# A change to a kernel

A Trainium2 kernel in raw Bass for eight cores. Each change is traced through the code before it is run; then its result is given, and at the end why.

## The inputs

From the reference program:

~~~python
kernel_name = 'mk_conv_preact_d2_conv_nchw128_c6f1c3'
~~~

The reference program's inputs, by name, type and shape, before any split over the cores:

~~~text
x: float32 [104, 128, 16, 16]
L0_conv_w_in: float32 [384, 128]
L0_conv_b_in: float32 [384]
L0_conv_w_out: float32 [128, 128]
L0_conv_b_out: float32 [128]
L1_conv_w_down: float32 [128, 128, 9]
L1_conv_w_up: float32 [128, 128, 9]
L1_conv_w_right: float32 [128, 128, 9]
L1_conv_w_left: float32 [128, 128, 9]
~~~

## The kernel

This version passes the check below. Parts that the changes do not touch are left out, as marked.

~~~python
from contextlib import ExitStack
import numpy as np
import concourse.bass as bass
from concourse import mybir
F32 = mybir.dt.float32
F32R = mybir.dt.float32r
ACT = mybir.ActivationFunctionType
ALU = mybir.AluOpType
AX = mybir.AxisListType
IMAGES, C, SIDE = 104, 128, 16
L = SIDE * SIDE
T = 26
B = IMAGES // T
CORES = 8
HEADS = 4
DH = C // HEADS
# ... lines 17 to 19 left out
STEPS = SIDE - 1
# ... lines 21 to 23 left out
PAIRS = TAPS // 2
QT = L // 128
UNITS = HEADS * QT
PARTS = 3 * DH
ROWS = PARTS + 2
# ... lines 29 to 35 stand in the diff
        angles += [(45 * j, -90 + 45 * i) for j in range(8)]
    angles = np.array(angles)
    d = np.abs(angles.reshape(T, 1, 2) - angles.reshape(1, T, 2))
    d = np.sum(np.minimum(d, 360 - d), axis=2)
    near = d == 45
# ... lines 41 to 50 left out
NEAR = neighbours()
ORDER = [25, 18, 19, 0, 10, 20, 11, 21, 12, 3, 13, 4, 2]
OWN = len(ORDER)
assert sorted(ORDER + [opposite(m) for m in ORDER]) == list(range(T))
for _m in range(T):
    assert sorted(opposite(n) for n in NEAR[_m]) == sorted(NEAR[opposite(_m)])
PREP = []
for _m in ORDER:
    PREP += [n for n in [_m] + NEAR[_m] if n not in PREP]
N = len(PREP)
QUERY = [PREP.index(m) for m in ORDER]
KEYS = [[PREP.index(n) for n in NEAR[m]] for m in ORDER]
assert all(len(n) in (3, 4) for n in KEYS)
NEEDS = [max(KEYS[p] + [QUERY[p]]) for p in range(OWN)]
# ... lines 65 to 104 stand in the diff
Y_TABLES = [slice(0, FULL), slice(FULL, OWN)]
Y_STAGE_SLOTS = (97, 99, 101)
FIRST_PAIRS_SLOT = 92
FIRST_ROWS = 4
# ... lines 109 to 125 stand in the diff
def sum_groups(p):
    tiles = range(2 * len(KEYS[p]))
    if p < OWN - 2:
        return [(tiles[0:4], POOL), (tiles[4:], POOL)]
    if p == OWN - 2:
# ... lines 131 to 154 left out
def live(p):
    return 0 <= p < OWN
def scored_at(s):
# ... lines 158 to 160 left out
    last = 2 * len(KEYS[p]) - 1
# ... lines 162 to 167 left out
def values_at(s):
    last = 2 * len(KEYS[OWN - 1]) - 1
# ... lines 170 to 173 left out
def at_least(engine, semaphore, count):
    if count > 0:
        engine.wait_ge(semaphore, count)
def build(nc, x, small, w_sweep, out):
# ... lines 178 to 180 left out
    with ctx:
        def sem(name):
            return ctx.enter_context(nc.semaphore(name))
        def sb(stack, name, shape, dt=F32):
            return stack.enter_context(nc.sbuf_tensor(name, shape, dt))
        cst = sb(ctx, "cst", [128, SMALL])
        minus_unit = sb(ctx, "minus_unit", [128, 128])
        ones = sb(ctx, "ones", [128, DH])
        out_bias = sb(ctx, "out_bias", [128, 1])
        x_all = sb(ctx, "x_all", [128, N, L])
        y_all = sb(ctx, "y_all", [128, OWN, L])
        w_first = sb(ctx, "w_first", [128, TAPS * C])
        stats = sb(ctx, "stats", [128, N, 6])
        stats_y = sb(ctx, "stats_y", [128, OWN, 6])
        work = sb(ctx, "work", [128, 7, N])
        norm = sb(ctx, "norm", [128, 2, N])
        norm_y = sb(ctx, "norm_y", [128, 2, OWN])
        warm = sb(ctx, "warm", [128, 512])
        table_in = sb(ctx, "table_in", [128, 2])
        parts = sb(attention, "parts", [128, PARTS_RING, 4, L], F32R)
        kstack = sb(attention, "kstack", [128, PLACES, HEADS, L], F32R)
        v = sb(attention, "v", [128, PLACES, QT * C])
        probs = sb(attention, "probs", [128, P_RING, HEADS * L])
        sums = sb(attention, "sums", [128, S_RING, HEADS * L])
        qstack = sb(attention, "qstack", [128, Q_RING, HEADS, L], F32R)
# ... lines 206 to 208 left out
        max_rows = sb(attention, "max_rows", [2 * UNITS, 2, 128], F32R)
# ... lines 210 to 216 left out
        before = sb(ctx, "before", [128, 2, 2, HALF * OWN])
# ... lines 218 to 221 left out
        ps_t = [ctx.enter_context(nc.psum_tensor(f"ps_t{i}", [128, 512], F32)) for i in range(2)]
        ps_m = [ctx.enter_context(nc.psum_tensor(f"ps_m{i}", [128, 512], F32)) for i in range(M_RING)]
        ps_o = [ctx.enter_context(nc.psum_tensor(f"ps_o{i}", [128, 512], F32)) for i in range(2)]
        ps_k = ctx.enter_context(nc.psum_tensor("ps_k", [128, 512], F32))
        ps_max = ps_k[0:2 * UNITS, 0:128]
        s_small = [sem(f"constants_loaded{i}") for i in range(2)]
        s_x = [sem(f"x_loaded{i}") for i in range(N)]
# ... lines 229 to 234 left out
        s_link = sem("dve_step")
        s_mean = sem("channel_means_made")
        s_var = sem("channel_variances_made")
        s_veps = sem("group_variance_plus_eps_made")
        s_ob = sem("value_bias_projected")
        s_ob2 = sem("output_bias_made")
        s_avg = sem("group_average_made")
# ... lines 242 to 247 stand in the diff
        s_vp = sem("v_projected")
        s_v = sem("v_copied")
        s_wr = [sem(f"k_parts_written{i}") for i in range(N)]
        s_wq = [sem(f"q_parts_written{i}") for i in range(N)]
        s_ks = [sem(f"keys_stacked{i}") for i in range(N)]
        s_qs = [sem(f"query_stacked{i}") for i in range(Q_RING)]
# ... lines 254 to 258 left out
        s_mc = sem("max_rows_copied")
        s_mk = [sem(f"max_stacked{i}") for i in range(2)]
# ... lines 261 to 282 left out
        s_sum = sem("evens_and_odds_added")
        s_kept = sem("even_positions_kept")
        s_pre = sem("last_column_prepared")
        s_oc = sem("output_column_made")
        s_out = sem("out_stored")
# ... lines 288 to 319 stand in the diff
            return (ps_m + ps_t)[(m - LAST_SCORES) % (M_RING + 2)], m - M_RING - 1 if m >= LAST_SCORES + M_RING else 0
        def last_in(bank_of, bank, j):
            return max([i + 1 for i in range(j) if bank_of(i) is bank], default=0)
        def line(d, at):
            return state[:, at, :, :] if d < 2 else state[:, :, at, :]
# ... lines 325 to 347 left out
        def add_tiles(engine, adder, s):
# ... lines 349 to 352 left out
            if begins:
                at_least(engine, s_d, products)
                first = probs[:, (tile - 1) % P_RING, :]
            else:
                engine.wait_ge(s_add[adder], before)
                first = sums[:, place, :]
            engine.tensor_tensor(sums[:, place, :], first, probs[:, tile % P_RING, :], ALU.add).then_inc(s_add[adder], 1)
        @block.sync
        def _(sp):
            sp.dma_start(x_all[:, 0, :], x[:, 0, :]).then_inc(s_x[0], 16)
            sp.dma_start(x_all[:, 1, :], x[:, 1, :]).then_inc(s_x[1], 16)
            sp.dma_start(x_all[:, 2, :], x[:, 2, :]).then_inc(s_x[2], 16)
            sp.dma_start(x_all[:, 3, :], x[:, 3, :]).then_inc(s_x[3], 16)
            sp.dma_start(cst[:, AVG:SMALL], small[:, AVG:SMALL]).then_inc(s_small[0], 16)
# ... lines 367 to 381 stand in the diff
                            sp.wait_ge(s_t, 2 * units_until(p - Q_RING))
                        for row, first, stop in ((0, 2, 3), (1, 2, 4)):
                            sp.dma_start(stack_rows(qstack, p % Q_RING, row, stop - first),
                                         stacked(QUERY[p], first, stop)).then_inc(s_qs[p % Q_RING], 16)
                for j in range(N):
                    if s != STACK_SLOT[j]:
                        continue
                    sp.wait_ge(s_wr[j], 16)
                    if BEFORE[j] is not None:
                        sp.wait_ge(s_t, 2 * units_until(LAST_USE[BEFORE[j]]))
                    for row, first, stop in ((0, 0, 2), (2, 0, 1)):
# ... lines 393 to 404 stand in the diff
            sp.dma_start(w_later[:, :, :], w_sweep[:, 1:4, :]).then_inc(s_w2, 16)
            for k, (lo, hi) in enumerate(OUT_GROUPS):
                if lo == 0:
                    sp.wait_ge(s_even, number(4 * STEPS))
                    sp.wait_ge(s_odd, 4 * STEPS)
                else:
                    sp.wait_ge(s_oc, 2 * (SIDE - lo))
                sp.dma_start(out[:, lo:hi, :], out_cols[:, lo:hi, :, :].rearrange("c w h i -> c w (h i)")
                             ).then_inc(s_out, 16)
            sp.wait_ge(s_out, 16 * len(OUT_GROUPS))
        @block.gpsimd
        def _(pool):
            pool.memset(ones[:, :], 1.0).then_inc(s_ones, 1)
            for k in range(PLACES):
                pool.wait_ge(s_ones, k + 1)
                pool.memset(kstack[PARTS:ROWS, k, :, :].bitcast(F32), 1.0).then_inc(s_ones, 1)
            pool.wait_ge(s_ones, PLACES + 1)
            def add_pairs(d, first, stop):
                w = taps(d).rearrange("c (k o) -> c k o", o=C)
                nc.gpsimd.tensor_tensor(w_pairs[:, d, first:stop, :], w[:, 2 * first + 1:2 * stop:2, :],
                                        w[:, 2 * first + 2:2 * stop + 1:2, :], ALU.add).then_inc(s_wp, stop - first)
# ... lines 426 to 443 left out
            nc.gpsimd.tensor_tensor(line(3, 0), line(3, 0), y_line(3, 0), ALU.add).then_inc(s_pre, 1)
            for j in range(STEPS):
                at, k = place(3, j), number(3 * STEPS + j)
                pool.wait_ge(s_even, k)
                nc.gpsimd.tensor_tensor(evens(out_cols[:, at, :, :]), by_position(before[:, k % 2, 0, :]),
                                        evens(y_line(3, at)), ALU.add).then_inc(s_oc, 1)
                pool.wait_ge(s_odd, 3 * STEPS + j)
                nc.gpsimd.tensor_tensor(odds(out_cols[:, at, :, :]), odds(line(3, at)),
                                        odds(y_line(3, at)), ALU.add).then_inc(s_oc, 1)
        @block.scalar
        def _(act):
            def square_root(which, images):
                act.wait_ge(s_veps, which + 1)
# ... lines 457 to 469 stand in the diff
                        act.wait_ge(s_t, 2 * n + half + 1)
                        if half == 0 and n >= P_RING:
                            act.wait_ge(s_pv, n - P_RING + 1)
                            user, uses = TILE_FREE[n - P_RING]
                            act.wait_ge(s_d if user == NONE else s_add[user], uses)
                        nc.scalar.activation(probs[:, n % P_RING, 512 * half:512 * half + 512],
                                             score_bank(2 * n + half)[0][:, :], ACT.Exp, scale=SCALE).then_inc(s_e, 1)
                if r == MAX_AT and live(i + 1):
                    p = i + 1
# ... lines 479 to 501 stand in the diff
                    if BEFORE[j] is not None:
                        act.wait_ge(s_pv, units_until(LAST_USE[BEFORE[j]]))
                    nc.scalar.activation(v[:, PLACE[j], :], v_bank(j)[:, 0:QT * C], ACT.Copy).then_inc(s_v, 1)
                if s == 8 * OWN:
                    nc.scalar.activation(table_in[:, 1:2], table_in[:, 0:1], ACT.Sqrt)
            def normalise(i, rows):
                columns = y_all[:, i, :].rearrange("c (h w) -> c h w", w=SIDE)
                nc.scalar.activation(state[:, rows, :, i], columns[:, rows, :], ACT.Identity,
                                     scale=norm_y[:, 0, i:i + 1], bias=norm_y[:, 1, i:i + 1]).then_inc(s_cols, 1)
            square_root(Y_TABLE, Y_TABLES[0])
            parts_stored(act)
            act.wait_ge(s_norm, Y_TABLE + 1)
# ... lines 514 to 516 left out
            act.wait_ge(s_norm, Y_TABLE + 2)
# ... lines 518 to 522 left out
        def _(dve):
            vec = nc.vector
            vec.memset(warm[:, :], 1.0).then_inc(s_warm, 1)
            vec.memset(table_in[:, :], 1.0).then_inc(s_warm, 1)
# ... lines 527 to 532 left out
            def norm_tables(which, stage, images, stat_of, table):
                both, var, veps, root, scratch, t2, r = (work[:, i, images] for i in range(7))
                stat = [stat_of[:, images, k] for k in range(6)]
                scale, bias = table[:, 0, images], table[:, 1, images]
                n = images.stop - images.start
                bank = average_bank(which)
                avg_both, avg_var = bank[:, 0:n], bank[:, 32:32 + n]
                if stage == 0:
                    dve.wait_ge(s_st if which >= Y_TABLE else s_stat, images.stop)
                    vec.tensor_tensor(both, stat[1], stat[4], ALU.add).then_inc(s_mean, 1)
                    vec.tensor_tensor(scratch, stat[2], stat[5], ALU.add)
                    link(vec.tensor_tensor(t2, stat[1], stat[4], ALU.subtract))
                    link(vec.tensor_tensor(t2, t2, t2, ALU.mult))
                    link(vec.scalar_tensor_tensor(var, scratch, 4.0 / L, t2, ALU.mult, ALU.add))
                elif stage == 1:
                    dve.wait_ge(s_avg, 2 * which + 1)
                    link(vec.tensor_tensor(t2, both, avg_both, ALU.subtract))
                    link(vec.tensor_tensor(scratch, t2, t2, ALU.mult))
                    vec.tensor_tensor(var, scratch, var, ALU.add).then_inc(s_var, 1)
                elif stage == 2:
                    dve.wait_ge(s_avg, 2 * which + 2)
                    vec.tensor_scalar(veps, avg_var, 0.25, EPS, ALU.mult, ALU.add).then_inc(s_veps, 1)
                else:
                    dve.wait_ge(s_rt, which + 1)
                    link(vec.reciprocal(r, root))
                    link(vec.scalar_tensor_tensor(scratch, r, -0.5, veps, ALU.mult, ALU.mult))
                    link(vec.tensor_tensor(scratch, scratch, r, ALU.mult))
                    link(vec.scalar_tensor_tensor(scale, scratch, 1.5, r, ALU.add, ALU.mult))
                    vec.scalar_tensor_tensor(bias, avg_both, -0.5, scale, ALU.mult, ALU.mult).then_inc(s_norm, 1)
            def statistics(images):
                for j in images:
                    dve.wait_ge(s_x[x_dma(j)], 16)
                    vec.bn_stats(stats[:, j, :], x_all[:, j, :]).then_inc(s_stat, 1)
            def row_maxima(p, w, half):
                n = len(KEYS[p][2 * half:2 * half + 2])
                m = 2 * (UNITS * p + w) + half
# ... lines 569 to 594 stand in the diff
                if live(q):
                    row_maxima(q, w, 0)
                if live(q):
                    row_maxima(q, w, 1)
                if r == 3 and live(i + 1):
                    p = i + 1
                    dve.wait_ge(s_mr, 2 * UNITS * (p + 1))
                    at_least(dve, s_mt, p - 1)
# ... lines 603 to 608 stand in the diff
                    vec.bn_stats(stats_y[:, p, :], y_all[:, p, :]).then_inc(s_st, 1)
                for half in range(2):
                    p = query_at(s, INVERT_AT[half])
                    if p is not None and not last_query(p):
                        lo = L // 2 * half
# ... lines 614 to 622 left out
                if p is not None and not last_query(p):
                    dve.wait_ge(s_rc, 2 * p + 2)
                    at_least(dve, s_op, p - 1)
                    vec.tensor_tensor(attn[:, p % 2, :], ps_o[p % 2][:, 0:L], recip[:, :], ALU.mult).then_inc(s_n, 1)
                p = query_at(s, Y_AT)
                if p is not None and not last_query(p):
                    dve.wait_ge(s_op, p + 1)
                    dve.wait_ge(s_ob2, 1)
                    vec.scalar_tensor_tensor(y_all[:, p, :], ps_o[p % 2][:, 0:L], out_bias[:, 0:1], x_all[:, QUERY[p], :],
                                             ALU.add, ALU.add).then_inc(s_y, 1)
# ... lines 633 to 662 left out
            for step in range(1, 4 * STEPS + 1):
                d, j = (step - 1) // STEPS, (step - 1) % STEPS + 1
                at, k, last = place(d, j), number(step), step == 4 * STEPS
# ... lines 666 to 686 left out
                vec.tensor_tensor(even_sum[:, :], conv_o[:, 0:HALF * OWN], even_conv[:, :], ALU.add).then_inc(s_es, 1)
# ... lines 688 to 690 left out
                vec.scalar_tensor_tensor(evens(out_cols[:, at, :, :]) if last else by_position(before[:, k % 2, 0, :]),
                                         by_position(even_sum[:, :]), 0.0, evens(line(d, at)),
                                         ALU.max, ALU.add).then_inc(s_even, 1)
                vec.tensor_tensor(odd_rest[:, :], conv_o[:, OWN:(HALF + 1) * OWN], even_conv[:, :], ALU.add).then_inc(s_or, 1)
                dve.wait_ge(s_ps, step)
                dve.wait_ge(s_or, step)
                vec.tensor_tensor(odd_conv[:, :], conv_s, odd_rest[:, :], ALU.subtract).then_inc(s_os, 1)
                dve.wait_ge(s_os, step)
                vec.scalar_tensor_tensor(odds(out_cols[:, at, :, :] if last else line(d, at)), by_position(odd_conv[:, :]), 0.0,
                                         odds(line(d, at)), ALU.max, ALU.add).then_inc(s_odd, 1)
                if not last:
                    dve.wait_ge(s_odd, step)
                    vec.tensor_tensor(by_position(before[:, k % 2, 1, :]), by_position(before[:, k % 2, 0, :]),
                                      odds(line(d, at)), ALU.add).then_inc(s_sum, 1)
        @block.tensor
        def _(pe):
            mm = nc.tensor.matmul
            def group_average(which, k, images):
                n = images.stop - images.start
                pe.wait_ge((s_mean, s_var)[k], which + 1)
                mm(average_bank(which)[:, 32 * k:32 * k + n], cst[:, AVG:AVG + 128], work[:, k, images],
                   start=True, stop=True).then_inc(s_avg, 1)
            def row_scores(p, w, half):
# ... lines 714 to 720 stand in the diff
                              qstack[0:PARTS, p % Q_RING, h, 128 * qt:128 * qt + 128],
                              kstack[0:PARTS, PLACE[j], h, :], start=True, stop=True)
                last.then_inc(s_ms, 1)
            def scores(p, u, half):
                n = UNIT0[p] + u
                j, kt = KEYS[p][u // 2], u % 2
                bank, emptied = score_bank(2 * n + half)
# ... lines 728 to 730 left out
                for k in range(2):
                    last = mm(bank[:, L * k:L * k + L],
                              kstack[0:ROWS, PLACE[j], 2 * half + k, 128 * kt:128 * kt + 128],
                              qstack[0:ROWS, p % Q_RING, 2 * half + k, :], start=True, stop=True)
                last.then_inc(s_t, 1)
            def max_rows_product(p, s):
                pe.wait_ge(s_mp, 2 * (p + 1))
                pe.wait_ge(s_v, last_in(v_bank, ps_k, sum(at < s for at in VALUE_SLOT)))
# ... lines 739 to 743 left out
                mm(ps_max, max_parts[:, p % 2, 0:2 * UNITS], minus_unit[:, :], start=False, stop=True).then_inc(s_mt, 1)
            def row_sums(products):
                for p, at, adder, added, ends in products:
# ... lines 747 to 751 left out
                    for h in range(HEADS):
                        last = mm(ps_o[p % 2][DH * h:DH * h + DH, L:2 * L], ones[:, :], tile[:, L * h:L * h + L],
                                  start=False, stop=ends, skip_group_check=True)
                    last.then_inc(s_d, 1)
            def keep_warm(times, bank):
                for _ in range(times):
                    mm(bank[:, :], warm[:, 0:128], warm[:, :], start=True, stop=True)
# ... lines 759 to 786 stand in the diff
                    if live(q):
                        row_scores(q, w, half)
                for p, u in scored_at(s)[1:]:
                    scores(p, u, 0)
                    scores(p, u, 1)
                row_sums([product for product in SUM_PRODUCTS.get(s, ()) if product[2] == NONE])
                for p, u in values_at(s):
                    if live(p) and u < 2 * len(KEYS[p]):
# ... lines 795 to 801 stand in the diff
                        pe.wait_ge(s_e, 2 * n + 2)
                        for h in range(HEADS):
                            last = mm(ps_o[p % 2][DH * h:DH * h + DH, 0:L],
                                      v[:, PLACE[j], C * kt + DH * h:C * kt + DH * h + DH],
                                      probs[:, n % P_RING, L * h:L * h + L],
                                      start=(u == 0), stop=(u == 2 * len(KEYS[p]) - 1), skip_group_check=True)
                        last.then_inc(s_pv, 1)
# ... lines 809 to 814 stand in the diff
                if p is not None and not last_query(p):
                    pe.wait_ge(s_n, p + 1)
                    mm(ps_o[p % 2][:, 0:L], cst[:, W_O:W_O + 128], attn[:, p % 2, :],
                       start=True, stop=True).then_inc(s_op, 1)
                if s in VALUE_SLOT:
# ... lines 820 to 850 stand in the diff
                pe.wait_ge(s_n, OWN + half)
                mm(ps_t[half][:, 0:L // 2], cst[:, W_O:W_O + 128], attn[:, (OWN - 1) % 2, L // 2 * half:L // 2 * (half + 1)],
                   start=True, stop=True).then_inc(s_op, 1)
            keep_warm(WARM_LAST[1], ps_m[0])
# ... lines 855 to 858 left out
            for step in range(1, 4 * STEPS + 1):
# ... lines 860 to 883 left out
                for i in range(TAPS // 2 + 1):
                    tap_at, shift = (i + 1) % (PAIRS + 1), (i + 1) % (PAIRS + 1) - PAIRS // 2
                    lo, hi = max(0, -shift), HALF - max(0, shift)
                    last = strips(by_position(conv_e)[:, lo:hi, :], tap(2 * tap_at), line_evens[:, lo + shift:hi + shift, :],
# ... lines 888 to 891 left out
                for i in range(PAIRS):
# ... lines 893 to 898 left out
                    last = strips(conv_o[:, lo:hi, :], tap(2 * i + 1), line_odds[:, lo + shift:hi + shift, :],
                                  i == 0, i == PAIRS - 1)
                last.then_inc(s_po, 1)
# ... lines 902 to 904 left out
def core_images(core):
    sample, half = divmod(core, 2)
    return [sample * T + (opposite(m) if half else m) for m in PREP]
def kernel(x, L0_conv_w_in, L0_conv_b_in, L0_conv_w_out, L0_conv_b_out,
# ... lines 909 to 912 left out
    average = np.kron(np.eye(C // GROUP, dtype=np.float32), np.full((GROUP, GROUP), 1.0 / GROUP, np.float32))
    by_channel = np.arange(C).reshape(HEADS, DH).T.reshape(C)
    orders = [by_channel, by_channel, np.arange(C)]
    b_in = np.asarray(L0_conv_b_in).reshape(3, C)
    small = np.concatenate(
# ... lines 918 to 924 stand in the diff
    images = np.asarray(x).reshape(IMAGES, C, L)
    maps = [{"x_dram": np.ascontiguousarray(images[core_images(core)].transpose(1, 0, 2)),
             "small_dram": small, "sweep_dram": sweeps} for core in range(CORES)]
    nc = _bacc.Bacc("TRN2", target_bir_lowering=False, num_devices=CORES)
    args = [nc.dram_tensor(name, a.shape, F32, kind="ExternalInput").ap() for name, a in maps[0].items()]
# ... lines 930 to 933 left out
    for core in range(CORES):
# ... lines 935 to 939 left out
~~~

## The check

Each version is built for the chip and then run in the instruction-level simulator with its race detector on. The run must end, and the outputs must be finite and agree with the reference within bounds. A version can fail by a data race, a semaphore race, a deadlock, NaN or inf, wrong values, a read of memory that it has not written, or a refusal by the build. The simulator fills memory that was never written with NaN and refuses most reads of bytes that still belong to an earlier tile.

## Change 1, to the kernel above

~~~diff
--- before.py
+++ after.py
@@ -29,7 +29,8 @@
 EPS = 1e-5
 W_Q, W_K, W_V, W_O, AVG, IDENT, BIAS = 0, 128, 256, 384, 512, 640, 768
 B_Q, B_K, B_V, B_O = BIAS, BIAS + 1, BIAS + 2, BIAS + 3
-SMALL = BIAS + 4
+STACK_BIAS = BIAS + 4
+SMALL = STACK_BIAS + 2 * HEADS
 def neighbours():
     angles = [(0, 90), (0, -90)]
     for i in range(1, 4):
@@ -65,40 +66,38 @@
 LAST_USE = [max(p for p in range(OWN) if j in KEYS[p]) for j in range(N)]
 UNIT0 = [2 * sum(len(n) for n in KEYS[:p]) for p in range(OWN + 1)]
 AHEAD = 12
-PREP_SLOT = [-43, -42, -41, -40, -36, -34, -32, -30, -5, -4, -3, 5, 13, 21, 29, 37, 45, 53, 61, 69]
-AT = {s: j for j, s in enumerate(PREP_SLOT)}
-FIRST_SLOT, LAST_SLOT = -44, 8 * OWN + 20
+FIRST_SLOT, LAST_SLOT = -12, 8 * OWN + 20
+FIRST_WRITE_SLOT = -40
 URGENT = NEEDS[0] + 1
-EARLY = sum(s < 0 for s in PREP_SLOT)
-LO_SLOT = [s + 3 for s in PREP_SLOT]
-VALUE_SLOT = {s + (5 if j < URGENT else 2 if j < EARLY else 4): j for j, s in enumerate(PREP_SLOT)}
-COPY_SLOT = {s + (6 if j < URGENT else 3 if j < EARLY else 5): j for j, s in enumerate(PREP_SLOT)}
+BY_SLOT = max(KEYS[1]) + 1
+assert 0 not in KEYS[0] and QUERY[0] == 0 and QUERY[1] in KEYS[0] and BY_SLOT == 7
+STACKS = [(QUERY[0], 1)] + [(j, 0) for j in KEYS[0]]
+K_JOB = [j not in KEYS[0] for j in range(N)]
+Q_JOB = [j in QUERY and j != QUERY[0] for j in range(N)]
+JOBS = [j for j in range(N) if K_JOB[j] or Q_JOB[j]]
+assert JOBS[:3] == [0, QUERY[1], URGENT]
+def jobs_until(j):
+    return sum(m <= j for m in JOBS)
+PREP_SLOT = [None] * BY_SLOT + [-12, -10, -5, -4, 5, 13, 21, 29, 37, 45, 53, 61, 69]
+AT = {s: j for j, s in enumerate(PREP_SLOT) if s is not None}
+EARLY = sum(s is None or s < 0 for s in PREP_SLOT)
+LO_AT = {s + 3: j for s, j in AT.items()}
+VALUE_SLOT = {-12: 0, -11: 1, -10: 2, -9: 3, -8: 4, -7: 5, -6: 6, -5: 7, -3: 8, -2: 9, -1: 10}
+VALUE_SLOT.update({s + 4: j for s, j in AT.items() if j >= EARLY})
+COPY_SLOT = {s + 1: j for s, j in VALUE_SLOT.items()}
 assert len(VALUE_SLOT) == len(COPY_SLOT) == N
-K_WRITE_SLOT = [s + 4 for s in PREP_SLOT]
-Q_WRITE_SLOT = [s + 4 for s in PREP_SLOT]
-STACK_SLOT = [s + 9 for s in PREP_SLOT]
-QUERY_SLOT = [max(8 * p - 22, PREP_SLOT[QUERY[p]] + 9) for p in range(OWN)]
-assert 0 not in KEYS[0] and QUERY[0] == 0 and QUERY[1] < URGENT and NEEDS[1] == URGENT + 2
-Q_WRITE_SLOT[0], QUERY_SLOT[0] = -40, -36
-K_WRITE_SLOT[1:URGENT] = range(-39, -40 + URGENT)
-STACK_SLOT[1:URGENT] = range(-35, -36 + URGENT)
-K_WRITE_SLOT[0], Q_WRITE_SLOT[QUERY[1]] = -31, -30
-K_WRITE_SLOT[URGENT:URGENT + 3] = -31, -29, -28
-STACK_SLOT[0], QUERY_SLOT[1] = -29, -28
-STACK_SLOT[URGENT:URGENT + 3] = -27, -26, -25
-Q_WRITE_SLOT[URGENT:URGENT + 4] = -21, -20, -24, -19
-K_WRITE_SLOT[URGENT + 3], STACK_SLOT[URGENT + 3] = -23, -22
-assert all(STACK_SLOT[j] <= 8 * p - AHEAD for p in range(OWN) for j in KEYS[p])
-assert all(QUERY_SLOT[p] <= 8 * p - AHEAD for p in range(OWN))
-TABLES = [slice(0, URGENT), slice(URGENT, 8), slice(8, N)]
-STAGE_SLOTS = [(FIRST_SLOT,) * 4, (-41, -40, -39, -38), (-28, -27, -26, -25)]
-STAGES_AT = {s: [(t, k) for t, slots in enumerate(STAGE_SLOTS) for k in range(4) if slots[k] == s]
-             for slots in STAGE_SLOTS for s in slots}
+K_WRITE_SLOT = [-40, None, None, None, -38, -37, -35, -31, -29, 0, 1] + [s + 4 for s in PREP_SLOT[EARLY:]]
+Q_WRITE_SLOT = [None, None, -39, None, -25, -1, -30, 3, 2, None, 3] + [s + 4 for s in PREP_SLOT[EARLY:]]
+STACK_SLOT = [-37, None, None, None, -34, -33, -32, -28, -1, 3, 6] + [s + 9 for s in PREP_SLOT[EARLY:]]
+QUERY_SLOT = [None, -36, -27, -24] + [max(8 * p - 22, Q_WRITE_SLOT[QUERY[p]] + 5) for p in range(4, OWN)]
+assert all(STACK_SLOT[j] <= 8 * p - AHEAD for p in range(3, OWN) for j in KEYS[p] if K_JOB[j])
+assert all(QUERY_SLOT[p] <= 8 * p - AHEAD for p in range(1, OWN))
+TABLES = [slice(0, URGENT), slice(URGENT, EARLY), slice(EARLY, N)]
+LAST_STAGES = {-5: 0, -4: 1, -3: 2, -1: 3}
+LAST_ROOT_SLOT = -2
 TABLE_OF = [1 + t for j in range(N) for t, images in enumerate(TABLES) if images.start <= j < images.stop]
-assert all(PREP_SLOT[j] > STAGE_SLOTS[TABLE_OF[j] - 1][3] for j in range(N))
-STATISTICS = {FIRST_SLOT: range(URGENT), -42: range(URGENT, 8), -37: range(8, 11), -36: range(11, 14),
-              -35: range(14, 16), -34: range(16, 18), -32: range(18, N)}
-assert sorted(sum((list(r) for r in STATISTICS.values()), [])) == list(range(N))
+STATISTICS = {-12: range(11, 12), -11: range(12, 13), -10: range(13, 14), -9: range(14, 15), -5: range(15, N)}
+assert sorted(sum((list(r) for r in STATISTICS.values()), [])) == list(range(EARLY, N))
 INVERT_AT, DIVIDE_AT, PROJECT_AT, Y_AT, Y_STATISTICS_AT = (11, 12), 13, 14, 15, 16
 UNIT_SLOT = -7
 FULL = OWN - 2
@@ -109,17 +108,18 @@
 PAIRS_FROM = 4
 MAX_AT = 5
 assert all((s - MAX_AT) % 8 == 0 for s in PREP_SLOT[EARLY:])
+ACT_ROWS = 2
 PLACE, BEFORE = [], []
 _busy = []
 for _j in range(N):
-    _free = [k for k, m in enumerate(_busy) if 8 * LAST_USE[m] + 10 < PREP_SLOT[_j]]
+    _free = [k for k, m in enumerate(_busy) if PREP_SLOT[_j] is not None and 8 * LAST_USE[m] + 10 < PREP_SLOT[_j]]
     _k = _free[0] if _free else len(_busy)
     BEFORE.append(_busy[_k] if _free else None)
     _busy[_k:_k + 1] = [_j]
     PLACE.append(_k)
 PLACES = len(_busy)
 P_RING, S_RING, Q_RING, G_RING, PARTS_RING, M_RING = 6, 2, 4, 4, 8, 3
-WARM_UP = (4, (1, 2), (0, 0), (1, 0))
+WARM_UP = (4, (1, 2))
 WARM_LAST = (1, 1, 1, 2)
 LAST_SCORES = 2 * (UNIT0[OWN - 2] + 8 * 2 - AHEAD)
 POOL, VECTOR, NONE = range(3)
@@ -242,6 +242,9 @@
         s_rt = sem("square_root_made")
         s_norm = sem("norm_tables_made")
         s_g = sem("g_made")
+        s_sp = sem("stacked_parts_projected")
+        s_sh = sem("stacked_hi_parts_made")
+        s_sl = sem("stacked_lo_parts_made")
         s_kq = sem("k_and_q_projected")
         s_hi = sem("hi_parts_made")
         s_lo = sem("lo_parts_made")
@@ -288,32 +291,43 @@
         Y_TABLE = len(TABLES)
         block = ctx.enter_context(nc.Block())
         def average_bank(which):
-            return ps_k if which >= Y_TABLE else ps_m[M_RING - 1]
+            return ps_k if which >= Y_TABLE else ps_t[0] if which == 2 else ps_m[M_RING - 1]
+        def g_of(j):
+            return probs[:, j // HEADS, L * (j % HEADS):L * (j % HEADS) + L] if j < EARLY else g[:, j % G_RING, :]
+        def stack_bank(u):
+            return (ps_t + ps_m)[u % 4]
+        def stack_head(n, h):
+            j, query = STACKS[n]
+            return qstack[0:PARTS, 0, h, :] if query else kstack[0:PARTS, PLACE[j], h, :]
+        def stack_bias(n, h, rows):
+            return cst[rows, STACK_BIAS + HEADS * STACKS[n][1] + h:STACK_BIAS + HEADS * STACKS[n][1] + h + 1]
         def pair_weights(d, i):
             return w_pairs[:, d, i, :]
         def parts_stored(engine):
             for j in range(N - PARTS_RING, N):
                 engine.wait_ge(s_wr[j], 16)
-                if own(j):
+                if Q_JOB[j]:
                     engine.wait_ge(s_wq[j], 16)
         def last_query(p):
             return p == OWN - 1
         def x_dma(j):
             return j if j < 4 else j - j % 4
-        def own(j):
-            return j in QUERY
         def units_until(p):
             return UNIT0[p + 1]
         def kq_bank(j):
-            if j < URGENT:
-                return (ps_t + ps_m[0:2])[j]
-            return ps_o[0] if j == EARLY - 1 else ps_t[j % 2] if j < EARLY else ps_k
+            if j < URGENT or j == EARLY - 1:
+                return ps_o[j % 4 // 2] if j < URGENT else ps_o[0]
+            return ps_t[j % 2] if j < EARLY else ps_k
+        def jobs_before(j):
+            return max([jobs_until(m) for m in JOBS if m < j and kq_bank(m) is kq_bank(j)], default=0)
         def v_bank(j):
             return ps_o[1] if j < EARLY and (j % 2 == (j < EARLY - 3)) else ps_k
         def stacked(j, first, stop):
             return parts_dram[j, first:stop].rearrange("k (d h) l -> (k d) (h l)", h=HEADS)
         def stack_rows(stack, at, row, parts):
             return stack[DH * row:DH * (row + parts), at, :, :].bitcast(F32).rearrange("r h l -> r (h l)")
+        def stacked_max(p):
+            return qstack[PARTS:ROWS, p % Q_RING, :, :].bitcast(F32).rearrange("p h (k l) -> p (h k) l", l=128)
         def score_bank(m):
             if m < LAST_SCORES:
                 return ps_t[m % 2], m - 1
@@ -367,15 +381,15 @@
             sp.dma_start(cst[:, 0:AVG], small[:, 0:AVG]).then_inc(s_small[1], 16)
             for j in range(4, N, 4):
                 sp.dma_start(x_all[:, j:j + 4, :], x[:, j:j + 4, :]).then_inc(s_x[j], 16)
-            for s in range(FIRST_SLOT, LAST_SLOT):
+            for s in range(FIRST_WRITE_SLOT, LAST_SLOT):
                 for first, slots, written in ((0, K_WRITE_SLOT, s_wr), (2, Q_WRITE_SLOT, s_wq)):
                     for j in range(N):
-                        if s == slots[j] and (first == 0 or own(j)):
-                            sp.wait_ge(s_lo, j + 1)
+                        if s == slots[j] and (K_JOB, Q_JOB)[first // 2][j]:
+                            sp.wait_ge(s_lo, jobs_until(j))
                             sp.dma_start(parts_dram[j, first:first + 2].rearrange("k c l -> c k l"),
                                          parts[:, j % PARTS_RING, first:first + 2, :].bitcast(F32)
                                          ).then_inc(written[j], 16)
-                for p in range(OWN):
+                for p in range(1, OWN):
                     if s == QUERY_SLOT[p]:
                         sp.wait_ge(s_wq[QUERY[p]], 16)
                         if p >= Q_RING:
@@ -393,12 +407,10 @@
                         sp.dma_start(stack_rows(kstack, PLACE[j], row, stop - first),
                                      stacked(j, first, stop)).then_inc(s_ks[j], 16)
                 i, r = divmod(s, 8)
-                if r == MAX_AT and live(i + 1):
+                if r == MAX_AT and live(i + 1) and i + 1 >= ACT_ROWS:
                     p = i + 1
                     sp.wait_ge(s_mc, p + 1)
-                    sp.dma_start(qstack[PARTS:ROWS, p % Q_RING, :, :].bitcast(F32)
-                                 .rearrange("p h (k l) -> p (h k) l", l=128),
-                                 max_rows[:, p % 2, :].bitcast(F32)).then_inc(s_mk[p % 2], 16)
+                    sp.dma_start(stacked_max(p), max_rows[:, p % 2, :].bitcast(F32)).then_inc(s_mk[p % 2], 16)
                 if s == 8:
                     sp.dma_start(w_first[:, :], w_sweep[:, 0, :]).then_inc(s_w, 16)
             sp.wait_ge(s_st, OWN)
@@ -457,13 +469,55 @@
                 nc.scalar.activation(work[:, 3, images], work[:, 2, images], ACT.Sqrt).then_inc(s_rt, 1)
             act.wait_ge(s_warm, 2)
             nc.scalar.activation(table_in[:, 1:2], table_in[:, 0:1], ACT.Sqrt)
+            def make_g(j):
+                act.wait_ge(s_norm, TABLE_OF[j])
+                if j >= EARLY:
+                    at_least(act, s_vp, j - G_RING + 1 if j - G_RING >= EARLY else 0)
+                nc.scalar.activation(g_of(j), x_all[:, j, :], ACT.Identity,
+                                     scale=norm[:, 0, j:j + 1], bias=norm[:, 1, j:j + 1]).then_inc(s_g, 1)
+            def stacked_hi(u):
+                n, heads = u // 2, range(2 * (u % 2), 2 * (u % 2) + 2)
+                act.wait_ge(s_sp, u + 1)
+                for k, h in enumerate(heads):
+                    last = nc.scalar.activation(stack_head(n, h), stack_bank(u)[0:PARTS, L * k:L * k + L], ACT.Identity,
+                                                bias=stack_bias(n, h, slice(0, PARTS)))
+                last.then_inc(s_sh, 1)
+            def hi_parts(j):
+                act.wait_ge(s_kq, jobs_until(j))
+                if j >= PARTS_RING:
+                    if K_JOB[j - PARTS_RING]:
+                        act.wait_ge(s_wr[j - PARTS_RING], 16)
+                    if Q_JOB[j - PARTS_RING]:
+                        act.wait_ge(s_wq[j - PARTS_RING], 16)
+                for k, bias in [(0, B_K)] * K_JOB[j] + [(1, B_Q)] * Q_JOB[j]:
+                    last = nc.scalar.activation(parts[:, j % PARTS_RING, 2 * k, :], kq_bank(j)[:, L * k:L * k + L],
+                                                ACT.Identity, bias=cst[:, bias:bias + 1])
+                last.then_inc(s_hi, 1)
+            square_root(0, TABLES[0])
+            for j in range(URGENT):
+                make_g(j)
+            stacked_hi(0)
+            stacked_hi(1)
+            hi_parts(0)
+            stacked_hi(2)
+            stacked_hi(3)
+            square_root(1, TABLES[1])
+            stacked_hi(4)
+            stacked_hi(5)
+            hi_parts(QUERY[1])
+            make_g(4)
+            stacked_hi(6)
+            stacked_hi(7)
+            make_g(5)
+            make_g(6)
+            hi_parts(4)
+            hi_parts(5)
+            hi_parts(6)
             for s in range(FIRST_SLOT, LAST_SLOT):
                 i, r = divmod(s, 8)
-                for t, stage in STAGES_AT.get(s, ()):
-                    if stage == 2:
-                        square_root(t, TABLES[t])
-                        if t == len(TABLES) - 1:
-                            nc.scalar.activation(table_in[:, 1:2], table_in[:, 0:1], ACT.Exp)
+                if s == LAST_ROOT_SLOT:
+                    square_root(2, TABLES[2])
+                    nc.scalar.activation(table_in[:, 1:2], table_in[:, 0:1], ACT.Exp)
                 if live(i) and r < 2 * len(KEYS[i]):
                     n = UNIT0[i] + r
                     for half in range(2):
@@ -479,23 +533,14 @@
                     act.wait_ge(s_mt, p + 1)
                     at_least(act, s_mk[p % 2], 16 * (p // 2))
                     nc.scalar.activation(max_rows[:, p % 2, :], ps_max, ACT.Copy).then_inc(s_mc, 1)
+                if r == MAX_AT and live(i + 1) and i + 1 < ACT_ROWS:
+                    p = i + 1
+                    act.wait_ge(s_mc, p + 1)
+                    act.dma_start(stacked_max(p), max_rows[:, p % 2, :].bitcast(F32)).then_inc(s_mk[p % 2], 16)
                 if s in AT:
-                    j = AT[s]
-                    act.wait_ge(s_norm, TABLE_OF[j])
-                    at_least(act, s_vp, j - G_RING + 1)
-                    nc.scalar.activation(g[:, j % G_RING, :], x_all[:, j, :], ACT.Identity,
-                                         scale=norm[:, 0, j:j + 1], bias=norm[:, 1, j:j + 1]).then_inc(s_g, 1)
+                    make_g(AT[s])
                 if s - 2 in AT:
-                    j = AT[s - 2]
-                    act.wait_ge(s_kq, j + 1)
-                    if j >= PARTS_RING:
-                        act.wait_ge(s_wr[j - PARTS_RING], 16)
-                        if own(j - PARTS_RING):
-                            act.wait_ge(s_wq[j - PARTS_RING], 16)
-                    for k, bias in enumerate((B_K, B_Q) if own(j) else (B_K,)):
-                        last = nc.scalar.activation(parts[:, j % PARTS_RING, 2 * k, :], kq_bank(j)[:, L * k:L * k + L],
-                                                    ACT.Identity, bias=cst[:, bias:bias + 1])
-                    last.then_inc(s_hi, 1)
+                    hi_parts(AT[s - 2])
                 if s in COPY_SLOT:
                     j = COPY_SLOT[s]
                     act.wait_ge(s_vp, j + 1)
@@ -569,26 +614,49 @@
                 dve.wait_ge(s_ms, m + 1)
                 vec.tensor_reduce(row_max[:, p % 2, w, half:half + 1], ps_m[m % M_RING][:, 0:n * L],
                                   AX.X, ALU.max).then_inc(s_mr, 1)
+            def stacked_lo(u):
+                n, heads = u // 2, range(2 * (u % 2), 2 * (u % 2) + 2)
+                rows = slice(2 * DH, 3 * DH) if STACKS[n][1] else slice(DH, 2 * DH)
+                dve.wait_ge(s_sh, u + 1)
+                for k, h in enumerate(heads):
+                    last = vec.scalar_tensor_tensor(stack_head(n, h)[rows], stack_bank(u)[rows, L * k:L * k + L],
+                                                    stack_bias(n, h, rows), stack_head(n, h)[rows].bitcast(F32),
+                                                    ALU.add, ALU.subtract)
+                last.then_inc(s_sl, 1)
+            def lo_parts(j):
+                dve.wait_ge(s_hi, jobs_until(j))
+                for k, bias in [(0, B_K)] * K_JOB[j] + [(1, B_Q)] * Q_JOB[j]:
+                    last = vec.scalar_tensor_tensor(
+                        parts[:, j % PARTS_RING, 2 * k + 1, :], kq_bank(j)[:, L * k:L * k + L], cst[:, bias:bias + 1],
+                        parts[:, j % PARTS_RING, 2 * k, :].bitcast(F32), ALU.add, ALU.subtract)
+                last.then_inc(s_lo, 1)
+            statistics(range(URGENT))
+            for stage in range(4):
+                norm_tables(0, stage, TABLES[0], stats, norm)
+            dve.wait_ge(s_ob, 1)
+            vec.tensor_scalar(out_bias[:, :], ps_k[:, 0:1], cst[:, B_O:B_O + 1], None, ALU.add).then_inc(s_ob2, 1)
+            statistics(range(URGENT, EARLY))
+            norm_tables(1, 0, TABLES[1], stats, norm)
+            stacked_lo(0)
+            stacked_lo(1)
+            norm_tables(1, 1, TABLES[1], stats, norm)
+            lo_parts(0)
+            norm_tables(1, 2, TABLES[1], stats, norm)
+            stacked_lo(2)
+            stacked_lo(3)
+            norm_tables(1, 3, TABLES[1], stats, norm)
+            stacked_lo(4)
+            stacked_lo(5)
+            lo_parts(QUERY[1])
+            stacked_lo(6)
+            stacked_lo(7)
+            lo_parts(4)
+            lo_parts(5)
+            lo_parts(6)
             for s in range(FIRST_SLOT, LAST_SLOT):
                 i, r = divmod(s, 8)
-                if s == FIRST_SLOT:
-                    statistics(STATISTICS[s])
-                for t, stage in STAGES_AT.get(s, ()):
-                    norm_tables(t, stage, TABLES[t], stats, norm)
-                for j in range(N):
-                    if s != LO_SLOT[j]:
-                        continue
-                    dve.wait_ge(s_hi, j + 1)
-                    for k, bias in enumerate((B_K, B_Q) if own(j) else (B_K,)):
-                        last = vec.scalar_tensor_tensor(
-                            parts[:, j % PARTS_RING, 2 * k + 1, :], kq_bank(j)[:, L * k:L * k + L], cst[:, bias:bias + 1],
-                            parts[:, j % PARTS_RING, 2 * k, :].bitcast(F32), ALU.add, ALU.subtract)
-                    last.then_inc(s_lo, 1)
-                if s > FIRST_SLOT:
-                    statistics(STATISTICS.get(s, ()))
-                if s == FIRST_SLOT:
-                    dve.wait_ge(s_ob, 1)
-                    vec.tensor_scalar(out_bias[:, :], ps_k[:, 0:1], cst[:, B_O:B_O + 1], None, ALU.add).then_inc(s_ob2, 1)
+                if s in LO_AT:
+                    lo_parts(LO_AT[s])
                 if s == UNIT_SLOT:
                     vec.tensor_scalar(minus_unit[:, :], cst[:, IDENT:IDENT + 128], -1.0, None, ALU.mult).then_inc(s_unit, 1)
                 q, w = divmod(s + AHEAD, 8)
@@ -603,6 +671,9 @@
                     for rounded in (True, False):
                         to = max_parts[:, p % 2, UNITS:2 * UNITS].bitcast(F32R) if rounded else max_parts[:, p % 2, 2 * UNITS:]
                         vec.tensor_reduce(to, row_max[:, p % 2, :, :], AX.X, ALU.max, negate=True).then_inc(s_mp, 1)
+                statistics(STATISTICS.get(s, ()))
+                if s in LAST_STAGES:
+                    norm_tables(2, LAST_STAGES[s], TABLES[2], stats, norm)
                 p = query_at(s, Y_STATISTICS_AT)
                 if p is not None and not last_query(p):
                     dve.wait_ge(s_y, p + 1)
@@ -714,7 +785,7 @@
                 h, qt = divmod(w, QT)
                 m = 2 * (UNITS * p + w) + half
                 if m == M_RING - 1:
-                    pe.wait_ge(s_norm, len(TABLES))
+                    pe.wait_ge(s_norm, 2)
                 at_least(pe, s_mr, m - M_RING + 1)
                 for k, j in enumerate(KEYS[p][2 * half:2 * half + 2]):
                     last = mm(ps_m[m % M_RING][:, L * k:L * k + L],
@@ -759,28 +830,69 @@
             pe.wait_ge(s_warm, 1)
             keep_warm(WARM_UP[0], ps_o[0])
             pe.wait_ge(s_small[0], 16)
+            def stacked_parts(n):
+                j, query = STACKS[n]
+                weights = W_Q if query else W_K
+                pe.wait_ge(s_g, j + 1)
+                for half in range(2):
+                    u = 2 * n + half
+                    at_least(pe, s_sl, u - 3)
+                    for k in range(2):
+                        h = 2 * half + k
+                        for row in range(0, PARTS, DH):
+                            last = mm(stack_bank(u)[row:row + DH, L * k:L * k + L], cst[:, weights + h:weights + C:HEADS],
+                                      g_of(j), start=True, stop=True)
+                    last.then_inc(s_sp, 1)
+            def k_and_q(j):
+                if j < EARLY:
+                    at_least(pe, s_lo, jobs_before(j))
+                else:
+                    pe.wait_ge(s_v, last_in(v_bank, ps_k, j))
+                pe.wait_ge(s_g, j + 1)
+                bank = kq_bank(j)
+                if K_JOB[j]:
+                    last = mm(bank[:, 0:L], cst[:, W_K:W_K + 128], g_of(j), start=True, stop=True)
+                if Q_JOB[j]:
+                    last = mm(bank[:, L:2 * L], cst[:, W_Q:W_Q + 128], g_of(j), start=True, stop=True)
+                last.then_inc(s_kq, 1)
+            for k in range(2):
+                group_average(0, k, TABLES[0])
+                if k == 0:
+                    pe.wait_ge(s_small[1], 16)
+                    mm(ps_k[:, 0:1], cst[:, W_O:W_O + 128], cst[:, B_V:B_V + 1],
+                       start=True, stop=True).then_inc(s_ob, 1)
+                keep_warm(WARM_UP[1][k], ps_o[0])
+            pe.wait_ge(s_small[1], 16)
+            stacked_parts(0)
+            k_and_q(0)
+            group_average(1, 0, TABLES[1])
+            stacked_parts(1)
+            group_average(1, 1, TABLES[1])
+            stacked_parts(2)
+            k_and_q(QUERY[1])
+            stacked_parts(3)
+            pe.wait_ge(s_sl, 6)
+            k_and_q(4)
+            k_and_q(5)
+            k_and_q(6)
             for s in range(FIRST_SLOT, LAST_SLOT):
                 i, r = divmod(s, 8)
-                for t, stage in STAGES_AT.get(s, ()):
-                    if stage < 2:
-                        group_average(t, stage, TABLES[t])
-                        if t == stage == 0:
-                            pe.wait_ge(s_small[1], 16)
-                            mm(ps_k[:, 0:1], cst[:, W_O:W_O + 128], cst[:, B_V:B_V + 1],
-                               start=True, stop=True).then_inc(s_ob, 1)
-                        keep_warm(WARM_UP[1 + t][stage], ps_o[0])
                 q, w = divmod(s + AHEAD, 8)
                 if (q, w) == (1, 0):
                     max_rows_product(0, s)
                 if live(q) and w == 0:
+                    if q == 0:
+                        pe.wait_ge(s_sl, 2 * len(STACKS))
                     for j in KEYS[q]:
-                        pe.wait_ge(s_ks[j], 32)
-                    pe.wait_ge(s_qs[q % Q_RING], 32 * (q // Q_RING + 1))
+                        if K_JOB[j]:
+                            pe.wait_ge(s_ks[j], 32)
+                    at_least(pe, s_qs[q % Q_RING], 32 * (q // Q_RING + (q % Q_RING > 0)))
                 if live(i) and r == 0:
                     pe.wait_ge(s_mk[i % 2], 16 * (i // 2 + 1))
                     pe.wait_ge(s_ones, 1 + max(PLACE[m] + 1 for m in KEYS[i]))
                     if i == 0:
-                        pe.wait_ge(s_lo, EARLY - 1)
+                        pe.wait_ge(s_lo, jobs_until(EARLY - 2))
+                        pe.wait_ge(s_norm, len(TABLES))
                 for half in range(2):
                     for p, u in scored_at(s)[:1]:
                         scores(p, u, half)
@@ -795,7 +907,7 @@
                         n = UNIT0[p] + u
                         j, kt = KEYS[p][u // 2], u % 2
                         if n == 0:
-                            pe.wait_ge(s_lo, EARLY)
+                            pe.wait_ge(s_lo, jobs_until(EARLY - 1))
                         if u == 0:
                             at_least(pe, s_y, p - 1)
                             pe.wait_ge(s_v, max(NEEDS[p] + 1, EARLY))
@@ -809,6 +921,9 @@
                 row_sums([product for product in SUM_PRODUCTS.get(s, ()) if product[2] != NONE])
                 if r == MAX_AT and live(i + 1) and i + 1 > 0:
                     max_rows_product(i + 1, s)
+                if LAST_STAGES.get(s, 2) < 2:
+                    pe.wait_ge(s_lo, jobs_until(8))
+                    group_average(2, LAST_STAGES[s], TABLES[2])
                 if s - 1 in Y_STAGE_SLOTS[0:2]:
                     group_average(Y_TABLE, Y_STAGE_SLOTS.index(s - 1), Y_TABLES[0])
                 p = query_at(s, PROJECT_AT)
@@ -820,31 +935,21 @@
                     j = VALUE_SLOT[s]
                     if j < EARLY:
                         at_least(pe, s_v, last_in(v_bank, v_bank(j), j))
+                        pe.wait_ge(s_lo, jobs_until(URGENT - 1))
                     else:
-                        pe.wait_ge(s_lo, j + 1)
+                        pe.wait_ge(s_lo, jobs_until(j))
                     if j == 0:
                         pe.wait_ge(s_ob2, 1)
                     if j == EARLY - 2:
                         pe.wait_ge(s_mc, 1)
                     for kt in range(QT):
-                        last = mm(v_bank(j)[:, C * kt:C * kt + C], g[:, j % G_RING, 128 * kt:128 * kt + 128],
+                        last = mm(v_bank(j)[:, C * kt:C * kt + C], g_of(j)[:, 128 * kt:128 * kt + 128],
                                   cst[:, W_V:W_V + 128], start=True, stop=True)
                     last.then_inc(s_vp, 1)
                 if s - 1 in AT:
-                    j = AT[s - 1]
-                    if j == 0:
-                        pe.wait_ge(s_small[1], 16)
-                    if j < EARLY:
-                        at_least(pe, s_lo, last_in(kq_bank, kq_bank(j), j))
-                    else:
-                        pe.wait_ge(s_v, last_in(v_bank, ps_k, j))
+                    if AT[s - 1] >= EARLY:
                         pe.wait_ge(s_mc, min(OWN, (s - MAX_AT) // 8 + 2))
-                    pe.wait_ge(s_g, j + 1)
-                    bank = kq_bank(j)
-                    last = mm(bank[:, 0:L], cst[:, W_K:W_K + 128], g[:, j % G_RING, :], start=True, stop=True)
-                    if own(j):
-                        last = mm(bank[:, L:2 * L], cst[:, W_Q:W_Q + 128], g[:, j % G_RING, :], start=True, stop=True)
-                    last.then_inc(s_kq, 1)
+                    k_and_q(AT[s - 1])
             pe.wait_ge(s_e, 2 * UNIT0[OWN])
             keep_warm(WARM_LAST[0], ps_m[0])
             for half in range(2):
@@ -918,7 +1023,8 @@
         [w_in[C * i:C * i + C][order].T for i, order in enumerate(orders)]
         + [np.asarray(L0_conv_w_out).T, average, np.eye(128, dtype=np.float32)]
         + [b_in[i][order].reshape(C, 1) for i, order in enumerate(orders)]
-        + [np.asarray(L0_conv_b_out).reshape(C, 1)], axis=1)
+        + [np.asarray(L0_conv_b_out).reshape(C, 1)]
+        + [np.tile(b_in[i].reshape(HEADS, DH).T, (C // DH, 1)) for i in (1, 0)], axis=1)
     small = np.ascontiguousarray(small)
     sweeps = np.stack([np.asarray(w) for w in (L1_conv_w_down, L1_conv_w_up, L1_conv_w_right, L1_conv_w_left)])
     sweeps = np.ascontiguousarray(sweeps.transpose(2, 0, 3, 1).reshape(C, 4, TAPS * C))
~~~

### Trace

1. Hunks in order.
- Constants: `STACK_BIAS`, and `SMALL` grows by 8 columns.
- Schedule: `JOBS`, slot lists, `TABLES`, `STATISTICS`.
- `PLACE`: None guard. `WARM_UP` is shortened.
- Semaphores `s_sp`, `s_sh`, `s_sl`.
- Bank helpers: `g_of` puts g for j<11 in `probs`; `stack_bank` uses ps_t and ps_m[0:2]; `average_bank(2)` is ps_t[0]; `kq_bank`.
- Sync: job counts, no query 0 DMA, max rows from p=2.
- Scalar: prologue, max-row DMA for p=0 and 1.
- Vector: prologue, stages of table 2.
- Tensor: prologue, waits.
- Host: 8 bias columns.

2. Numbers. From the angles and ORDER, with the unseen pole rule taken as four neighbours (it gives N=20, matching the slot lists), QUERY = 0,2,6,4,5,8,7,12,11,13,14,15,10. KEYS[0]=[1,2,3], KEYS[1]=[4,5,6,0], KEYS[2]=[7,2,8], KEYS[3]=[2,8,9,3]. So URGENT=4, BY_SLOT=7, EARLY=11. JOBS = 0,2,4,5,6,7,..., and jobs_until gives 0→1, 2→2, 4→3, 5→4, 6→5, 7→6, 8→7, 9→8, 10→9. Each None in the write lists falls on an absent job (K: 1,2,3; Q: 0,1,3,9). The asserts hold: STACK_SLOT[9]=3≤12, STACK_SLOT[10]=6≤20, QUERY_SLOT[4]=10≤20.

3. Is the directly built stack the same layout as the DMA one? The query DMA gives rows hi,hi,lo; the key DMA gives hi,lo,hi. `stacked_lo` uses rows 64:96 for the query and 32:64 for a key, which matches. Column `weights+h` step 4 is position 4d+h, and `by_channel` puts channel 32h+d there; 32 columns result. The bias tile `b_in[i].reshape(HEADS, DH).T` has channel 32h+d at row d, with i=1 (K) first, and `HEADS * STACKS[n][1]` picks Q for the query. The values agree.

4. Operand legality. The matmul outputs start at partitions 0, 32, 64, each with 32 rows. A second `start=True` in the bank clears bits, not data (the Trainium skill's PSUM page), and each group is a single matmul. In `stacked_lo`, PSUM input, SBUF input, scalar and output all start in the same quadrant, with only one tensor from PSUM. The F32R destination has the form `parts` already has. Growth in `cst` is 32 bytes per partition.

5. Prologue, as a cycle hunt. PE: averages of table 0, stack 0 (ps_t[0], ps_t[1]), K of 0 (ps_o[0]), average (1,0), stack 1 (ps_m[0], ps_m[1]), average (1,1), stack 2, Q of 2 (ps_o[1]), stack 3, s_sl≥6, jobs 4,5,6.
ACT: g 0..3, hi 0,1, parts 0, hi 2,3, root 1, hi 4,5, parts 2, g4, hi 6,7, g5, g6, parts 4,5,6.
DVE: s_mean=2, lo 0,1, stage 1, parts 0, stage 2, lo 2,3, stage 3, lo 4,5, parts 2, lo 6,7, parts 4,5,6.
Average (1,1) needs s_var≥2, which comes after lo 1 and stage 1 and needs only s_avg≥3. Root 1 needs s_veps≥2, after parts 0 and s_avg≥4; PE reaches that with stack 1. Stage 3 needs root 1, which sits after hi 3 only. Job 6 needs s_lo≥3 from parts 4, whose s_kq≥3 is earlier. No cycle forms.

6. Bank reuse in the prologue. Stack u=4 waits s_sl≥1, u=7 waits s_sl≥4, each naming the previous user of the bank. Job 4 overwrites ps_t[0] and job 5 ps_t[1], whose users are u=4 and 5: `pe.wait_ge(s_sl, 6)`. Average table 1 reuses ps_m[2] after table 0's stage 3; PE had already waited on g(0), which needs s_norm≥1. Row scores m=0,1 follow `s_sl>=8`; m=2 follows s_norm≥2. Both are covered.

7. Could the ps_t[0] average of table 2 collide? At -5, PE waits s_lo≥7 (job 8, the last user) then s_mean≥3. Job 9 goes to ps_t[1] after s_lo≥6, job 10 to ps_o[0] after s_lo≥1. Slot 0 scores wait s_norm≥3 and s_lo≥8. DVE stage 0 at -5 follows row maxima of s_ms 16, issued earlier on PE in that slot. Stage 2 at -3, root at -2, stage 3 at -1: ordered, and no loop.

8. `g_of(j)` in `probs`: does exp overwrite live data? Slots 0,1,2 hold g 0..3, 4..7, 8..10. Last reads on PE are the value projections: 3 at -9, 7 at -5, 10 at -1; k_and_q(10) is at -3. Exp n waits s_t≥2n+1. `scored_at` is left out, but the guard waits for scores sit at r==0 of slot 0; MATMULs complete in program order by the TensorE page, so s_t=1 follows all projections. Later g: j=11..14 take fresh slots of `g`; j=15 waits s_vp≥12, covering value 11.

9. Value banks. Value 0 (ps_k) waits s_ob2 and s_lo≥2; value 1 (ps_o[1]) follows that same wait, which freed Q of 2. Value 2 waits s_v≥1. max_rows_product(0) at -4 counts 8 earlier value slots, last ps_k user 6, s_v≥7; copy 6 is ACT slot -5. Value 9 at -2 waits s_mc≥1; ACT copies at -3. Value 10 waits s_v≥9, copy 8 at -2. Fine.

10. Sync order. K0, Q2, K4, K5, stack 0, query 1, K6, stacks 4,5,6 need only s_lo≤5, all from the prologue, so PE's s=-4 wait on s_ks 4,5,6,0 and s_qs[1] is met. Then K7 (s_lo≥6), Q6, K8 (7), stack 7, queries 2 and 3, Q5, stack 8. Row scores of p=2 at slot 4 need 7 and 8, with nothing later in front. Key 2 has no DMA and is covered by s_sl≥8.

11. Counts. s_qs[0]: query 0 adds none, p=4 waits 32, p=8 waits 64, p=12 waits 96; the others wait 32, 64, then 96. The slot 0 query DMA for p=4 waits s_t≥12. Ring reuse of `parts`: hi 8 waits s_wr[0]; hi 10 waits s_wq[2]; 9 and 11 replace nothing; hi 12 waits both of 4; 13 waits s_wq[5], issued at sync slot -1.

12. Max-row DMA on two queues: s_mk[0] gets p=0 from ACT and p=2 from sync. Sync waits s_mc≥3, and the p=2 copy waits s_mk[0]≥16, so p=0 has landed. s_mk[1] is alike. ACT waits s_mc on its own copy before the DMA.

13. Statistics: s_stat reaches 4, 11, then 20 at slot -5 ahead of stage 0. g(9), g(10) use table 2 of the count (s_norm≥2), g(11) at slot 5 waits 3.

14. Weighing. No fault found. The riskiest access is exp writing over g held in `probs`, closed by `act.wait_ge(s_t, 2 * n + half + 1)` with PE order. Remaining doubt lies in the unseen `scored_at`, any unseen use of the removed `own`, and the builder's view of the step-4 weights. The forecast is a pass.

Verdict before the run: it passes the check (chance of passing: 86 in 100).

### Result

The version passed the check.

## Why change 1 passed

A near version failed with a data race:

~~~text
PsumBankConflict: PSUM bank conflict (core 0): DVE READ(ps_k) and the earlier PE WRITE(ps_k) both use PSUM bank 7, partitions 0-31, and nothing orders them: the earlier instruction is PE instruction #6 and engine DVE is only synchronized with PE instructions through #5.
Prior Instruction I-3366 :  PE Matmult wait:S[constants_loaded1]>=16 out=[dt.float32@ps_k_set:[[512, 128], [1, 1]]] in=[dt.float32@cst_set+770:[[780, 128], [1, 1]], dt.float32@cst_set+384:[[780, 128], [1, 128]]] start_tensor_calc=True stop_tensor_calc=True tile_size=(128, 128) tile_position=(0, 0)  update:S[value_bias_projected]++1
[cut]
~~~

From that version to this one:

~~~diff
--- before.py
+++ after.py
@@ -292,5 +292,5 @@
         block = ctx.enter_context(nc.Block())
         def average_bank(which):
-            return ps_k[:, 0:64] if which >= Y_TABLE else ps_k[:, L:L + 64]
+            return ps_k if which >= Y_TABLE else ps_t[0] if which == 2 else ps_m[M_RING - 1]
         def g_of(j):
             return probs[:, j // HEADS, L * (j % HEADS):L * (j % HEADS) + L] if j < EARLY else g[:, j % G_RING, :]
@@ -317,5 +317,5 @@
         def kq_bank(j):
             if j < URGENT or j == EARLY - 1:
-                return ps_o[0]
+                return ps_o[j % 4 // 2] if j < URGENT else ps_o[0]
             return ps_t[j % 2] if j < EARLY else ps_k
         def jobs_before(j):
@@ -785,4 +785,6 @@
                 h, qt = divmod(w, QT)
                 m = 2 * (UNITS * p + w) + half
+                if m == M_RING - 1:
+                    pe.wait_ge(s_norm, 2)
                 at_least(pe, s_mr, m - M_RING + 1)
                 for k, j in enumerate(KEYS[p][2 * half:2 * half + 2]):
@@ -891,4 +893,5 @@
                     if i == 0:
                         pe.wait_ge(s_lo, jobs_until(EARLY - 2))
+                        pe.wait_ge(s_norm, len(TABLES))
                 for half in range(2):
                     for p, u in scored_at(s)[:1]:
@@ -920,4 +923,5 @@
                     max_rows_product(i + 1, s)
                 if LAST_STAGES.get(s, 2) < 2:
+                    pe.wait_ge(s_lo, jobs_until(8))
                     group_average(2, LAST_STAGES[s], TABLES[2])
                 if s - 1 in Y_STAGE_SLOTS[0:2]:
@@ -932,4 +936,5 @@
                     if j < EARLY:
                         at_least(pe, s_v, last_in(v_bank, v_bank(j), j))
+                        pe.wait_ge(s_lo, jobs_until(URGENT - 1))
                     else:
                         pe.wait_ge(s_lo, jobs_until(j))
~~~

The tightest place is the start. PE issues four warm-up products, the first group average, then the value-bias product into `ps_k[:, 0:1]`. DVE stage 1 waits only `s_avg` ≥ 1 before it reads `avg_both`, so nothing orders that read against the bias product.

In the near version `average_bank(0)` was `ps_k[:, L:L + 64]`. The columns are disjoint, but the bank is the same. The message fits: DVE is synchronized with PE through #5 (4 + 1), and #6 is the bias product that increments `value_bias_projected`. The printed part of the message does not name the DVE instruction, but the code leaves only the stage 1 read: stage 2 waits `s_avg` ≥ 2 and the `out_bias` read waits `s_ob` ≥ 1, and PE reaches neither count before #6 completes.

Here `average_bank` returns `ps_m[M_RING - 1]` for tables 0 and 1, so that read and the bias product lie in different banks. DVE's own read of `ps_k` follows `dve.wait_ge(s_ob, 1)`.

The diff also adds waits for the new banks. `pe.wait_ge(s_norm, 2)` holds row score m=2 off ps_m[2]. `pe.wait_ge(s_lo, jobs_until(8))` holds table 2's average off ps_t[0] until job 8 is drained, and `pe.wait_ge(s_norm, len(TABLES))` holds back the slot 0 scores.

The rule is in the message and the PSUM skill page: two engines in one bank and quadrant must be ordered, whatever the columns.

The trace in hindsight. The forecast was right. Steps 6 and 7 decided it, by finding for each new average bank the wait that precedes its next user. Step 10's list skips Q4, written at slot -25 under `s_lo` ≥ 3, which changes nothing. The trace never set the bias product beside the DVE read of the first average, the pair that broke the near version; step 6 names ps_m[2], which implies its separation without saying so. Step 2 assumed the pole neighbours, and step 8 rests partly on the left-out `scored_at`. The pass settles the doubts in step 14 for the simulator, the build's view of the weights included. The chip was not run.

To carry over. When a change moves a small PSUM result to another bank, list every access of any engine to that whole bank, from its previous users to its next ones, disjoint columns included, and find what orders each pair from two engines.
